# A change to a kernel

A Trainium2 kernel in raw Bass. Each change is traced through the code before it is run; then its result is given, and at the end why.

## The inputs

From the reference program:

~~~python
kernel_name = 'mk_conv_preact_d2_conv_nchw384_r2_e15f68'
~~~

The reference program's inputs, by name, type and shape:

~~~text
x: float32 [16, 192, 32, 32]
L0_conv_in_proj_w: float32 [844, 192]
L0_conv_conv_w: float32 [448, 1, 3, 3]
L0_conv_conv_b: float32 [448]
L0_conv_dt_bias: float32 [12]
L0_conv_A_log: float32 [12]
L0_conv_D: float32 [12]
L0_conv_norm_w: float32 [384]
L0_conv_norm_b: float32 [384]
L0_conv_out_proj_w: float32 [192, 384]
L1_conv_W_proj: float32 [416, 192]
L1_conv_b_proj: float32 [416]
L1_conv_A_log: float32 [192, 16]
L1_conv_D: float32 [192]
L1_conv_dt_bias: float32 [192]
L1_conv_W_out: float32 [192, 192]
L1_conv_b_out: float32 [192]
~~~

## The kernel

This version passes the check below. Parts that the changes do not touch are left out, as marked.

~~~python
from contextlib import ExitStack
import concourse.bass as bass
from concourse import mybir
ALU = mybir.AluOpType
ACT = mybir.ActivationFunctionType
F32 = mybir.dt.float32
BF16 = mybir.dt.bfloat16
AX_X = mybir.AxisListType.X
P = 128
B, C, H, W = 16, 192, 32, 32
L = H * W
Q = 128
NCH = L // Q
CB_ = C - P
GROUP = 6
GEPS = 1e-5
LEPS = 1e-5
DI = 384
NS = 32
NH = 12
HD = 32
XM = DI // P
CONVD = DI + 2 * NS
PROJ0 = 2 * DI + 2 * NS + NH
ZD = DI + NH
HPB = 4
NRB = NH // HPB
MASKED = -1e30
S1 = 16
PROJ1 = 2 * C + 2 * S1
BLK = 32
SG = P // BLK
NG = S1 // SG
NB = C // BLK
WB = P // BLK
HALF = L // 2
CPH = HALF // Q
HU = NG * NB
UNITS = 2 * HU
SLOTS = UNITS
FILLS = 9
FILL_AT = (4, 4, 5, 5, 6, 6, 6, 7, 7)
CONV_UNITS = ((0, 0), (0, 1), (1, 0), (1, 1), (3, 0), (2, 0), (2, 1))
NCONV = len(CONV_UNITS)
BC_UNIT = 4
CONV_AT = (9, 9, 10, 10, 11, 12, 12)
STORE_AT = ((0, 8), (1, 9), (3, 10), (2, 11))
STAGED_FILLS = (2, 4, 9, 6)
IM_AT = (10, 10, 11, 12, 12, 13, 13)
IM_SLOTS = 3
CONV_BANKS = (6, 7, 6, 7, 5, 6, 7)
PW = W + 1
NBLK = CONVD // BLK
IMROWS = 18
IML = IMROWS * PW
STAGE = (H + 2) * PW + 2
BSTAGE = IML + 2
def evacuated(u):
    return u - (u > BC_UNIT)
SSD_AT = 14
SSD_LAST = 9
PRE_AT = SSD_AT + 2 * (NCH - 1) + SSD_LAST
P1_AT = (4, 4, 5, 8, 9, 10)
END_AT = (37, 10)
END_STEPS = 4
COL_DB, COL_D, COL_BC = C, 2 * P, 2 * C
WCOLS = 2 * C + 2 * S1
PIECE = (0, 2)
MID = 1
P1_TILES = (("dA", 0), ("BC", 0), ("xA", 0), ("xdB", 0), ("xdB", 1), ("dA", 1), ("xA", 1), ("BC", 1))
K_BC, K_XA, K_MID, K_D2, K_X2 = 2, 3, 5, 6, 7
K_ALL = len(P1_TILES)
BC_STORE_AT, MID_STORE_AT, LAST_STORE_AT = 5, 6, 8
SLOTS_DU, DRING, WRING, HRING, CRING = 4, 3, 2, 3, 6
LEAD = 3
BATCH = 4
BATCHES = UNITS // BATCH
HALF_BATCHES = HU // BATCH
WIDE = NG * WB
WIDE_BATCHES = WIDE // BATCH
def unit(i):
    p = i % HU
    if p < WIDE:
        return p // WB, p % WB
    return (p - WIDE) // (NB - WB), WB + (p - WIDE) % (NB - WB)
def last_of_group(i0, g):
    return i0 + WIDE + (NB - WB) * (g + 1) - 1
def block_load(i):
    return i // HU * NB + unit(i)[1]
LOADS = 2 * NB
FIRST_USE = [min(i for i in range(UNITS) if block_load(i) == j) for j in range(LOADS)]
LAST_USE = [max(i for i in range(UNITS) if block_load(i) == j) for j in range(LOADS)]
class Signal:
    def __init__(self, sem, per_image):
        self.sem, self.per_image = sem, per_image
    def at(self, n, k):
        return n * self.per_image + k
class Steps:
    def __init__(self, eng, raised, n):
        self.eng, self.raised, self.n, self.done = eng, raised, n, 0
    def __call__(self, ins):
        self.done += 1
        ins.then_inc(self.raised.sem, 1)
        self.eng.wait_ge(self.raised.sem, self.raised.at(self.n, self.done))
def build(nc, scratch, x_d, inw_d, cw_d, cb_d, dtb_d, alog0_d, d0_d, nw_d, nb_d, outw_d,
          wp_d, bp_d, alog1_d, d1_d, dtb1_d, wo_d, bo_d, out_d):
    with ExitStack() as ctx:
        def sb(name, shape, dt=F32):
            return ctx.enter_context(nc.sbuf_tensor(name, shape, dt))
        def sem(name):
            return ctx.enter_context(nc.semaphore(name))
        def sig(name, per_image):
            return Signal(sem(name), per_image)
        bank = [ctx.enter_context(nc.psum_tensor(f"bank{i}", [P, 512], F32)) for i in range(8)]
        B_GATE, B_OUT, B_YSUM = 0, 1, 2
        B_XY, B_CBT, B_STATE = 3, 4, 5
        B_LAST = ((6, 7), (0, 1))
        FILL_BANKS = (3, 4, 5)
        B_CSUM = 3
        ROW_BANKS = (6, 6, 7)
        P1_BANKS = (3, 4, 5, 6, 7, 0, 5, 6)
        ident = sb("ident", [P, P])
        identb = sb("identb", [P, P], BF16)
        upper = sb("upper", [P, P])
        ones = sb("ones", [P, P])
        maskneg = sb("maskneg", [P, P], BF16)
        sel = sb("sel", [P, BLK])
        ga = sb("ga", [P, 43 * GROUP])
        gb = sb("gb", [P, 43 * GROUP])
        neghalf = sb("neghalf", [P, 2])
        wt0a = sb("wt0a", [P, PROJ0])
        wt0b = sb("wt0b", [P, PROJ0])
        wo0 = sb("wo0", [P, XM, 2 * P])
        wt1a = sb("wt1a", [P, WCOLS])
        wt1b = sb("wt1b", [P, WCOLS])
        wo1a = sb("wo1a", [P, C])
        wo1b = sb("wo1b", [P, C])
        diag1a = sb("diag1a", [P, P])
        diag1b = sb("diag1b", [P, P])
        cwx = sb("cwx", [3 * BLK, NBLK, 3])
        wcv = sb("wcv", [3 * BLK, NBLK * 3, BLK])
        cb = sb("cb", [P, XM + 1])
        dtb = sb("dtb", [P, NH])
        aneg0 = sb("aneg0", [P, NH])
        dcol = sb("dcol", [P, XM])
        diagd = sb("diagd", [P, XM, P])
        nwc = sb("nwc", [P, XM])
        nbc = sb("nbc", [P, XM])
        aneg1 = sb("aneg1", [P, NG * NB])
        d1c = sb("d1c", [P, 2])
        boc = sb("boc", [P, 2])
        xa = sb("xa", [P, L])
        xb = sb("xb", [CB_, L])
        xna = sb("xna", [P, L])
        xnb = sb("xnb", [P, L])
        st = sb("st", [P, 2, 2, 6])
        mv = sb("mv", [P, 2, 2])
        spare = sb("spare", [P, 1])
        gm = sb("gm", [P, 2])
        gd = sb("gd", [P, 2])
        gq = sb("gq", [P, 2])
        gv = sb("gv", [P, 2])
        gr = sb("gr", [P, 2])
        stage = [sb(f"stage{k}", [P, STAGE]) for k in range(2)]
        bcst = sb("bcst", [P, BSTAGE])
        xs = [sb(f"xs{m}", [P, L]) for m in range(XM)]
        bs = sb("bs", [P, L])
        cs_ = sb("cs_", [P, L])
        dtx = sb("dtx", [P, NCH, NH])
        dte = sb("dte", [P, NCH, NH])
        dtl = sb("dtl", [P, NCH, NH])
        dtu = sb("dtu", [P, NCH, NH])
        dt0 = sb("dt0", [P, NCH, NH])
        da0 = sb("da0", [P, NCH, NH])
        csum = sb("csum", [P, 2, NCH, NH])
        lndt = dtl
        ncs = sb("ncs", [P, NCH, NH])
        cexp = sb("cexp", [P, 2, NCH, NH])
        wend = sb("wend", [P, NCH, NH])
        cbt = sb("cbt", [P, 2, Q])
        state = sb("state", [P, DI])
        lst = sb("lst", [P, 2, 6])
        lmv = sb("lmv", [P, 2, 2])
        lve = sb("lve", [P, 2])
        lrs = sb("lrs", [P, 2])
        ssd = sb("ssd", [P, 2 * NH * Q + 2 * (DI + P) + 4 * 2 * DI])
        at = [0]
        def part(n):
            at[0] += n
            return ssd[:, at[0] - n:at[0]]
        att = part(2 * NH * Q).rearrange("p (a h q) -> p a h q", a=2, q=Q)
        xtok = part(2 * (DI + P)).rearrange("p (a d) -> p a d", a=2)
        xw = part(2 * DI).rearrange("p (a d) -> p a d", a=2)
        yint = part(2 * DI).rearrange("p (a d) -> p a d", a=2)
        y0 = part(2 * DI).rearrange("p (a d) -> p a d", a=2)
        yzt = part(2 * DI).rearrange("p (a m q) -> p a m q", a=2, q=Q)
        im = ssd[:, 0:IM_SLOTS * 4 * IML].rearrange("p (s k d) -> p s k d", k=4, d=IML)
        x1a = [sb(f"x1a{p}", [P, L]) for p in range(2)]
        x1b = [sb(f"x1b{p}", [CB_, L]) for p in range(2)]
        xcm = sb("xcm", [P, 3, HALF])
        bcrep = sb("bcrep", [P, NG, 2, HALF])
        delta = sb("delta", [P, 3, HALF])
        u1 = sb("u1", [P, 3, HALF])
        durep = sb("durep", [P, SLOTS_DU, 2, HALF])
        dec = sb("dec", [P, DRING, HALF])
        wr = sb("wr", [P, WRING, HALF])
        bcm = ssd[0:2 * S1, 12 * HALF:14 * HALF].rearrange("p (h t) -> p h t", h=2)
        kept = scratch.rearrange("a w c l -> a (w c l)").rearrange("a (h c k t) -> a h c k t", h=2, c=C, k=2)
        bc_d = nc.dram_tensor("bc_rows", (2, S1, 2, HALF), F32, kind="Internal").ap()
        staged_d = nc.dram_tensor("staged", (XM + 1, P, STAGE), F32, kind="Internal").ap()
        hst = sb("hst", [P, HRING, HALF])
        carry = sb("carry", [P, HU])
        hc = sb("hc", [P, CRING, HALF])
        y1a = sb("y1a", [P, HALF])
        y1b = sb("y1b", [P, HALF])
        attv = ssd[:, 0:2 * NH * Q]
        sp_e = attv[:, 0:3 * HALF].rearrange("p (c d) -> p c d", d=HALF)
        sp_l = attv[:, 3 * HALF:6 * HALF].rearrange("p (c d) -> p c d", d=HALF)
        s_const = sem("constants_made")
        s_pool = sem("pool_constants")
        s_wload = sem("weights_loaded")
        s_wps = sem("weight_transposed")
        s_wev = sem("weight_copied")
        s_prep = sem("weights_prepared")
        x_loaded = sig("x_loaded", 32)
        stats_ready = sig("stats_ready", 4)
        gmean_ps = sig("gmean_ps", 2)
        gdev_ready = sig("gdev_ready", 2)
        gvar_ps = sig("gvar_ps", 2)
        gve_ready = sig("gve_ready", 2)
        grstd_ready = sig("grstd_ready", 2)
        xn_ready = sig("xn_ready", 4)
        fill_ps = sig("fill_ps", FILLS)
        fill_copied = sig("fill_copied", FILLS)
        im_landed = [sig(f"im_landed{k}", 16 * 3 * len(range(k, NCONV, IM_SLOTS))) for k in range(IM_SLOTS)]
        staged_out = [sig(f"staged_out{m}", 16) for m in range(XM + 1)]
        conv_ps = sig("conv_ps", NCONV)
        conv_done = sig("conv_done", NCONV - 1)
        silu_done = sig("silu_done", 2 * XM + 4)
        dtx_ready = sig("dtx_ready", 1)
        dte_ready = sig("dte_ready", 1)
        dtl_ready = sig("dtl_ready", 1)
        da_ready = sig("da_ready", 1)
        cs_ps = sig("cs_ps", 1)
        csum_ready = sig("csum_ready", 1)
        lndt_ready = sig("lndt_ready", 1)
        ncs_ready = sig("ncs_ready", 1)
        cexp_ready = sig("cexp_ready", 1)
        wexp_ready = sig("wexp_ready", 1)
        wend_ready = sig("wend_ready", 1)
        xt_ps = sig("xt_ps", NCH)
        xt_copied = sig("xt_copied", NCH)
        cb_ps = sig("cb_ps", NCH)
        cbt_copied = sig("cbt_copied", NCH)
        row_ps = sig("row_ps", NCH * NRB)
        row_exp = sig("row_exp", NCH * NRB)
        att_ready = sig("att_ready", 2 * NCH)
        xw_ready = sig("xw_ready", NCH - 1)
        state_ps = sig("state_ps", NCH - 1)
        inter_ps = sig("inter_ps", NCH - 1)
        state_ready = sig("state_ready", NCH - 1)
        yint_ready = sig("yint_ready", NCH - 1)
        y_ps = sig("y_ps", NCH)
        y0_ready = sig("y0_ready", NCH)
        lve_ready = sig("lve_ready", NCH)
        lrs_ready = sig("lrs_ready", NCH)
        ynorm_ready = sig("ynorm_ready", NCH)
        yt_ps = sig("yt_ps", NCH)
        yt_made = sig("yt_made", NCH)
        z_ps = sig("z_ps", NCH)
        gated = sig("gated", NCH)
        o0_ps = sig("o0_ps", NCH)
        x1_ready = sig("x1_ready", 2 * NCH)
        p1_ps = sig("p1_ps", K_ALL)
        p1_copied = sig("p1_copied", K_ALL)
        spe_ready = sig("spe_ready", 3)
# ... lines 277 to 290 left out
        hc_ready = sig("hc_ready", UNITS)
        y_sum_ps = sig("y_sum_ps", BATCHES)
        y1_copied = sig("y1_copied", 4)
        x1_ps = sig("x1_ps", 4)
# ... lines 295 to 302 left out
        def bc(ap, shape):
            return ap.to_broadcast(shape)
        def chunk_at(s, stage):
            c, odd = divmod(s - SSD_AT - stage, 2)
            return c if not odd and 0 <= c < NCH else -1
        def passes(eng, run):
            run(-1, 1, False, False, True)
            run(0, 0, True, False, True)
            with eng.Fori(0, (B - 2) // 2) as i:
                run(2 * i + 1, 1, True, True, True)
                run(2 * i + 2, 0, True, True, True)
            run(B - 1, 1, True, True, False)
            run(B, 0, False, True, False)
# ... lines 316 to 355 left out
            def load(dst, src):
                sp.dma_start(dst, src, allow_slow_non_contiguous=True).then_inc(s_wload, 16)
                n[0] += 1
            def load_x(k):
                sp.dma_start(xa[:, :], x_d[k, 0:P, :]).then_inc(x_loaded.sem, 16)
                sp.dma_start(xb[:, :], x_d[k, P:C, :]).then_inc(x_loaded.sem, 16)
# ... lines 362 to 399 left out
            def keep(par, which, src, piece, done):
                if piece == MID:
                    for h in range(2):
                        sp.dma_start(kept[par, h, P:C, which, :],
                                     src[h * CB_:(h + 1) * CB_, MID, :]).then_inc(done.sem, 16)
                else:
                    h = piece // 2
                    sp.dma_start(kept[par, h, 0:P, which, :], src[:, piece, :]).then_inc(done.sem, 16)
            def keep_rows(h):
                for w in range(2):
                    sp.dma_start(bc_d[h, :, w, :], bcm[w * S1:(w + 1) * S1, h, :]).then_inc(kept_bc.sem, 16)
            def read_block(j, par):
                hf, k = divmod(j, NB)
                src = kept[par, hf, k * BLK:(k + 1) * BLK, :, :].rearrange("d k t -> d (k t)").unsqueeze(0)
                dst = durep[:, j % SLOTS_DU, :, :].rearrange("p k t -> p (k t)")
                sp.dma_start(dst, bc(src, [SG, BLK, 2 * HALF])).then_inc(du_read[j % SLOTS_DU].sem, 16)
            def read_rows(hf, g):
                src = bc_d[hf, SG * g:SG * (g + 1), :, :].rearrange("n w t -> n (w t)").unsqueeze(1)
                dst = bcrep[:, g, :, :].rearrange("p w t -> p (w t)")
                sp.dma_start(dst, bc(src, [SG, BLK, 2 * HALF])).then_inc(bc_read[g].sem, 16)
# ... lines 420 to 452 left out
            def store_staged(n, m):
                sp.wait_ge(fill_copied.sem, fill_copied.at(n, STAGED_FILLS[m]))
                src, w = (stage[m % 2], STAGE) if m < XM else (bcst, BSTAGE)
                sp.dma_start(staged_d[m, :, 0:w], src[:, :]).then_inc(staged_out[m].sem, 16)
# ... lines 457 to 517 left out
        def _(pool):
            done = [0]
            def made_before(ins):
                done[0] += 1
                ins.then_inc(s_pool, 1)
                pool.wait_ge(s_pool, done[0])
# ... lines 524 to 558 left out
            def group_rstd(n, g):
                pool.wait_ge(gve_ready.sem, gve_ready.at(n, g + 1))
                nc.gpsimd.tensor_tensor(gr[:, :], gv[:, :], neghalf[:, :], ALU.pow).then_inc(grstd_ready.sem, 1)
            def scaled_x(n, c):
                pool.wait_ge(xt_copied.sem, xt_copied.at(n, c + 1))
                if c == 0:
                    pool.wait_ge(wend_ready.sem, wend_ready.at(n, 1))
                if c >= 2:
                    pool.wait_ge(state_ps.sem, state_ps.at(n, c - 1))
                nc.gpsimd.tensor_tensor(xw[:, c % 2, :].rearrange("p (h d) -> p h d", d=HD),
                                        xtok[:, c % 2, 0:DI].rearrange("p (h d) -> p h d", d=HD),
                                        bc(wend[:, c, :].unsqueeze(2), [P, NH, HD]), ALU.mult).then_inc(xw_ready.sem, 1)
            def attention(n, c, h0, h1):
                pool.wait_ge(row_exp.sem, row_exp.at(n, NRB * c + h1 // HPB))
                pool.wait_ge(cbt_copied.sem, cbt_copied.at(n, c + 1))
                a = att[:, c % 2, h0:h1, :]
                nc.gpsimd.tensor_tensor(a, a, bc(cbt[:, c % 2, :].unsqueeze(1), [P, h1 - h0, Q]),
                                        ALU.mult).then_inc(att_ready.sem, 1)
            def layer_rstd(n, c):
                pool.wait_ge(lve_ready.sem, lve_ready.at(n, c + 1))
                nc.gpsimd.tensor_tensor(lrs[:, c % 2:c % 2 + 1], lve[:, c % 2:c % 2 + 1], neghalf[:, 0:1],
                                        ALU.pow).then_inc(lrs_ready.sem, 1)
# ... lines 581 to 596 left out
            def second_half(n, s, par):
                for piece in (MID, 2):
                    if s == piece + 1:
                        pool.wait_ge(delta_ready.sem, delta_ready.at(n, piece + 1))
                        pool.wait_ge(p1_copied.sem, p1_copied.at(n, (K_MID, K_X2)[piece - 1]))
                        nc.gpsimd.tensor_tensor(u1[:, piece, :], delta[:, piece, :], xcm[:, piece, :], ALU.mult).then_inc(u1_later.sem, 1)
            def states_by_c(n, i, prev):
                hf, (g, k) = i // HU, unit(i)
                pool.wait_ge(scanned.sem, scanned.at(n, i + 1))
                if k == 0:
                    pool.wait_ge(bc_read[g].sem, bc_read[g].at(n, 16 * (hf + 1)))
                if i == last_of_group(0, 0):
                    pool.wait_ge(kept_bc.sem, kept_bc.at(n, 16 * 4))
                if i >= CRING or prev:
                    pool.wait_ge(y_sum_ps.sem, y_sum_ps.at(n, (i - CRING) // BATCH + 1))
                nc.gpsimd.tensor_tensor(hc[:, i % CRING, :], hst[:, i % HRING, :], bcrep[:, g, 1, :],
                                        ALU.mult).then_inc(hc_ready.sem, 1)
            def run(b, par, scan, end, first):
                for s in range(SLOTS if scan or first else 2):
                    if s < 2:
                        if end:
                            states_by_c(b - 1, UNITS - 2 + s, False)
                    elif scan:
                        states_by_c(b, s - 2, end)
                    if scan:
                        second_half(b, s, par)
                    if first:
                        first_block(b + 1, s)
            passes(pool, run)
        @block.scalar
        def _(act):
# ... lines 628 to 638 left out
            def staged(t, r0):
                return t[:, r0 * PW + 1:r0 * PW + 1 + 16 * PW].rearrange("p (r w) -> p r w", w=PW)[:, :, 0:W]
            def copy_conv(n, u):
                m, h = CONV_UNITS[u]
                act.wait_ge(conv_ps.sem, conv_ps.at(n, u + 1))
                nc.scalar.activation(xs[m][:, h * HALF:(h + 1) * HALF], bank[CONV_BANKS[u]][:, :], ACT.Identity,
                                     bias=cb[:, m:m + 1]).then_inc(conv_done.sem, 1)
# ... lines 646 to 662 left out
            def exp_rows(n, c, r):
                act.wait_ge(row_ps.sem, row_ps.at(n, NRB * c + r + 1))
                if r == 0 and c == 0:
                    act.wait_ge(ncs_ready.sem, ncs_ready.at(n, 1))
                if r == 0 and c >= 2:
                    act.wait_ge(y_ps.sem, y_ps.at(n, c - 1))
                for k in range(HPB):
                    h = HPB * r + k
                    ins = nc.scalar.activation(att[:, c % 2, h, :], bank[ROW_BANKS[r]][:, k * Q:(k + 1) * Q], ACT.Exp,
                                               bias=ncs[:, c, h:h + 1])
                ins.then_inc(row_exp.sem, 1)
# ... lines 674 to 752 left out
            def softplus_parts(n, h, step):
                cc = slice(h, h + 1)
                act.wait_ge(p1_copied.sem, p1_copied.at(n, (1, K_MID, K_D2)[h]))
                act.wait_ge(y_ps.sem, y_ps.at(n, NCH))
                step(nc.scalar.activation(sp_e[:, cc, :], delta[:, cc, :], ACT.Abs))
                nc.scalar.activation(sp_e[:, cc, :], sp_e[:, cc, :], ACT.Exp, scale=-1.0).then_inc(spe_ready.sem, 1)
                act.wait_ge(spe_ready.sem, spe_ready.at(n, h + 1))
                nc.scalar.activation(sp_l[:, cc, :], sp_e[:, cc, :], ACT.Ln, bias=1.0).then_inc(spl_ready.sem, 1)
            def second_half(n, s, par, step):
                if s == 0:
                    softplus_parts(n, MID, step)
                for k in range(K_MID, K_ALL):
                    if s == k - K_MID:
                        copy_projected(n, k, False)
                if s == 1:
                    softplus_parts(n, 2, step)
            def decay(n, i, prev):
                (g, k), j = unit(i), block_load(i)
                if i == FIRST_USE[j]:
                    read = du_read[j % SLOTS_DU]
                    act.wait_ge(read.sem, read.at(n, 16 * (j // SLOTS_DU + 1)))
                if i >= DRING or prev:
                    act.wait_ge(scanned.sem, scanned.at(n, i - DRING + 1))
                nc.scalar.activation(dec[:, i % DRING, :], durep[:, j % SLOTS_DU, 0, :], ACT.Exp,
                                     scale=aneg1[:, g * NB + k:g * NB + k + 1]).then_inc(decay_ready.sem, 1)
            def copy_wide(n, hf):
                act.wait_ge(y_sum_ps.sem, y_sum_ps.at(n, HALF_BATCHES * hf + WIDE_BATCHES))
                nc.scalar.copy(y1a[:, :], bank[B_YSUM][:, :]).then_inc(y1_copied.sem, 1)
            def copy_rest(n, hf):
                r = slice(hf * CB_, (hf + 1) * CB_)
                act.wait_ge(y_sum_ps.sem, y_sum_ps.at(n, HALF_BATCHES * (hf + 1)))
                nc.scalar.copy(y1b[r, :], bank[B_YSUM][r, :]).then_inc(y1_copied.sem, 1)
            def finish(n, s, h, par):
                j = s - END_AT[h]
                t = slice(h * HALF, (h + 1) * HALF)
                if j == 1:
                    act.wait_ge(o1_ps.sem, o1_ps.at(n, 2 * h + 1))
                    nc.scalar.activation(x1a[par][:, t], bank[B_LAST[h][0]][:, :], ACT.Identity,
                                         bias=boc[:, 0:1]).then_inc(out_ready.sem, 1)
                if j == 3:
                    act.wait_ge(o1_ps.sem, o1_ps.at(n, 2 * h + 2))
                    nc.scalar.activation(x1b[par][:, t], bank[B_LAST[h][1]][0:CB_, :], ACT.Identity,
                                         bias=boc[0:CB_, 1:2]).then_inc(out_ready.sem, 1)
            def run(b, par, scan, end, first):
                step = Steps(act, act_steps, b + 1)
                mid_step = Steps(act, act_mid_steps, b)
                for s in range(SLOTS if scan or first else END_AT[1] + END_STEPS):
                    if scan:
                        decay(b, s, end)
                    if scan:
                        second_half(b, s, par, mid_step)
                    if first:
                        first_block(b + 1, s, step, 1 - par, scan, end)
                    if scan:
                        if 2 <= s < HU + 2:
                            act.wait_ge(scanned.sem, scanned.at(b, s - 1))
                            nc.scalar.copy(carry[:, s - 2:s - 1], hst[:, (s - 2) % HRING, HALF - 1:HALF]).then_inc(carried.sem, 1)
                        for hf in range(2):
                            if s == hf * HU + BATCH * WIDE_BATCHES + 2:
                                copy_wide(b, hf)
                        if s == HU + 2:
                            copy_rest(b, 0)
                    if end:
                        if s == 2:
                            copy_rest(b - 1, 1)
                        finish(b - 1, s, 1, 1 - par)
                    if scan:
                        finish(b, s, 0, par)
                    if first:
                        silu(b + 1, s)
                assert not first or step.done == ACT_STEPS, step.done
# ... lines 824 to 841 left out
            def channel_stats(t, k, n, h):
                return nc.vector.bn_stats(st[0:n, k, h, :], t[:, h * HALF:(h + 1) * HALF])
            def channel_moments():
                nc.vector.memset(spare[:, :], 0.0)
                nc.vector.bn_aggr(mv[:, 0, :], st[:, 0, :, :].rearrange("p a s -> p (a s)")).then_inc(stats_ready.sem, 1)
                nc.vector.bn_aggr(mv[0:CB_, 1, :], st[0:CB_, 1, :, :].rearrange("p a s -> p (a s)")).then_inc(stats_ready.sem, 1)
            def group_deviation(n, g, step):
                dve.wait_ge(gmean_ps.sem, gmean_ps.at(n, g + 1))
                step(nc.vector.tensor_scalar(gm[:, :], bank[3][:, 0:2], 1.0 / GROUP, None, ALU.mult))
                step(nc.vector.tensor_tensor(gd[:, :], mv[:, :, 0], gm[:, :], ALU.subtract))
                step(nc.vector.tensor_tensor(gd[:, :], gd[:, :], gd[:, :], ALU.mult))
                nc.vector.tensor_tensor(gq[:, :], gd[:, :], mv[:, :, 1], ALU.add).then_inc(gdev_ready.sem, 1)
            def group_variance(n, g):
                dve.wait_ge(gvar_ps.sem, gvar_ps.at(n, g + 1))
                nc.vector.tensor_scalar(gv[:, :], bank[4][:, 0:2], 1.0 / GROUP, GEPS, ALU.mult, ALU.add).then_inc(gve_ready.sem, 1)
            def normalise_groups(n, g, ta, tb):
                dve.wait_ge(grstd_ready.sem, grstd_ready.at(n, g + 1))
                nc.vector.tensor_scalar(xna[:, :], ta, gm[:, 0:1], gr[:, 0:1], ALU.subtract, ALU.mult).then_inc(xn_ready.sem, 1)
                nc.vector.tensor_scalar(xnb[0:CB_, :], tb, gm[0:CB_, 1:2], gr[0:CB_, 1:2],
                                        ALU.subtract, ALU.mult).then_inc(xn_ready.sem, 1)
            def softplus(v, e, l, u, out, step):
                step(nc.vector.tensor_scalar(u, e, 1.0, None, ALU.add))
                step(nc.vector.scalar_tensor_tensor(u, u, -1.0, e, ALU.add, ALU.subtract))
                step(nc.vector.tensor_tensor(u, l, u, ALU.subtract))
                return nc.vector.scalar_tensor_tensor(out, v, 0.0, u, ALU.max, ALU.add)
            def carry_state(n, c, step):
                sv = state[0:NS, :].rearrange("p (h d) -> p h d", d=HD)
                dve.wait_ge(state_ps.sem, state_ps.at(n, c + 1))
                if c == 0:
                    nc.vector.tensor_copy(state[0:NS, :], bank[B_STATE][0:NS, 0:DI]).then_inc(state_ready.sem, 1)
                    return
                step(nc.vector.tensor_tensor(sv, sv, bc(cexp[0:NS, 1, c, :].unsqueeze(2), [NS, NH, HD]), ALU.mult))
                nc.vector.tensor_tensor(state[0:NS, :], state[0:NS, :], bank[B_STATE][0:NS, 0:DI], ALU.add).then_inc(state_ready.sem, 1)
            def from_state(n, c):
                dve.wait_ge(inter_ps.sem, inter_ps.at(n, c))
                nc.vector.tensor_tensor(yint[:, c % 2, :].rearrange("p (h d) -> p h d", d=HD),
                                        bank[B_STATE][:, 0:DI].rearrange("p (h d) -> p h d", d=HD),
                                        bc(cexp[:, 0, c, :].unsqueeze(2), [P, NH, HD]), ALU.mult).then_inc(yint_ready.sem, 1)
# ... lines 880 to 894 left out
            def normalise(n, c):
                dve.wait_ge(lrs_ready.sem, lrs_ready.at(n, c + 1))
                nc.vector.tensor_scalar(y0[:, c % 2, :], y0[:, c % 2, :], lmv[:, c % 2, 0:1], lrs[:, c % 2:c % 2 + 1],
                                        ALU.subtract, ALU.mult).then_inc(ynorm_ready.sem, 1)
            def gate(n, c):
                dve.wait_ge(yt_made.sem, yt_made.at(n, c + 1))
                dve.wait_ge(z_ps.sem, z_ps.at(n, c + 1))
                yz = yzt[:, c % 2, :, :].rearrange("p m q -> p (m q)")
                nc.vector.tensor_tensor(yz, yz, bank[B_GATE][:, 0:DI], ALU.mult).then_inc(gated.sem, 1)
            def residual(n, c, par):
                dve.wait_ge(o0_ps.sem, o0_ps.at(n, c + 1))
                t = slice(c * Q, (c + 1) * Q)
                nc.vector.tensor_tensor(x1a[par][:, t], bank[B_OUT][:, 0:Q], xa[:, t], ALU.add).then_inc(x1_ready.sem, 1)
                nc.vector.tensor_tensor(x1b[par][:, t], bank[B_OUT][0:CB_, Q:2 * Q], xb[:, t], ALU.add).then_inc(x1_ready.sem, 1)
# ... lines 909 to 986 left out
            def softplus_piece(n, h, step):
                cc = slice(h, h + 1)
                dve.wait_ge(spl_ready.sem, spl_ready.at(n, h + 1))
                d = delta[:, cc, :]
                softplus(d, sp_e[:, cc, :], sp_l[:, cc, :], u1[:, cc, :], d, step).then_inc(delta_ready.sem, 1)
# ... lines 992 to 1005 left out
            def scan_unit(n, i, prev):
                hf, g = i // HU, i % HU
                dve.wait_ge(decay_ready.sem, decay_ready.at(n, i + 1))
                dve.wait_ge(w_made.sem, w_made.at(n, i + 1))
                if i >= HRING or prev:
                    dve.wait_ge(hc_ready.sem, hc_ready.at(n, i - HRING + 1))
                    if HRING <= i < HU + HRING:
                        dve.wait_ge(carried.sem, carried.at(n, i - HRING + 1))
                if hf:
                    dve.wait_ge(carried.sem, carried.at(n, g + 1))
                nc.vector.tensor_tensor_scan(hst[:, i % HRING, :], dec[:, i % DRING, :], wr[:, i % WRING, :],
                                             carry[:, g:g + 1] if hf else 0.0, ALU.mult, ALU.add).then_inc(scanned.sem, 1)
            def run(b, par, scan, end, first):
                step = Steps(dve, dve_steps, b + 1)
                mid_step = Steps(dve, dve_mid_steps, b)
                for s in range(SLOTS if scan or first else END_AT[1] + END_STEPS):
                    if first:
                        first_block_soon(b + 1, s, step, 1 - par, scan, end)
                    if s == 0:
                        if end:
                            scan_unit(b - 1, UNITS - 1, False)
                    elif scan:
                        scan_unit(b, s - 1, end)
                    if scan:
                        inputs(b, s, end)
                        for piece in (MID, 2):
                            if s == piece:
                                softplus_piece(b, piece, mid_step)
                    if first:
                        first_block_later(b + 1, s, step, 1 - par, end)
                assert not first or step.done == DVE_STEPS, step.done
            passes(dve, run)
        @block.tensor
        def _(pe):
# ... lines 1040 to 1047 left out
            def mm(out, lhsT, rhs, start, stop):
                return nc.tensor.matmul(out, lhsT, rhs, start=start, stop=stop, skip_group_check=True)
            def group_sum(out, stats):
                for m in range(2):
                    mm(out[:, m:m + 1], ga[:, m * P:(m + 1) * P], stats[0], True, False)
                    ins = mm(out[:, m:m + 1], gb[:, m * P:(m + 1) * P], stats[1], False, True)
                return ins
            def group_means(n, g):
                pe.wait_ge(stats_ready.sem, stats_ready.at(n, 2 * g + 2))
                group_sum(bank[3], (mv[:, 0, 0:1], mv[:, 1, 0:1])).then_inc(gmean_ps.sem, 1)
            def group_variances(n, g):
                pe.wait_ge(gdev_ready.sem, gdev_ready.at(n, g + 1))
                group_sum(bank[4], (gq[:, 0:1], gq[:, 1:2])).then_inc(gvar_ps.sem, 1)
# ... lines 1061 to 1086 left out
                m, h = CONV_UNITS[u]
                slot = u % IM_SLOTS
                if u == BC_UNIT:
                    pe.wait_ge(fill_copied.sem, fill_copied.at(n, FILLS))
                elif u >= 2:
                    pe.wait_ge(conv_done.sem, conv_done.at(n, evacuated(u) - 1))
                if u in (1, 3):
                    m2 = {1: XM, 3: 2}[u]
                    pe.wait_ge(staged_out[m2].sem, staged_out[m2].at(n, 16))
                pe.wait_ge(im_landed[slot].sem, im_landed[slot].at(n, 16 * 3 * (u // IM_SLOTS + 1)))
                for y in range(3):
                    for k in range(4):
                        blk = 4 * m + k if m < XM else 4 * XM + k % 2
                        v = im[0:3 * BLK, slot, k, y * PW:y * PW + 16 * PW].rearrange("p (r w) -> p r w", w=PW)[:, :, 0:W]
                        o = bank[CONV_BANKS[u]][k * BLK:(k + 1) * BLK, :].rearrange("p (r w) -> p r w", w=W)
                        ins = mm(o, wcv[:, 3 * blk + y, :], v, y == 0, y == 2)
                ins.then_inc(conv_ps.sem, 1)
            def rows(n, c, r):
                ps = bank[ROW_BANKS[r]]
                for k in range(HPB):
                    h = HPB * r + k
                    nc.tensor.matmul(ps[:, k * Q:(k + 1) * Q], bc(csum[:, 0, c, h:h + 1], [P, P]), ident[:, :],
                                     start=(k == 0), stop=False, is_transpose=True, skip_group_check=True)
                mm(ps[:, :].rearrange("p (h q) -> p h q", q=Q), identb[:, :],
                   bc(maskneg[:, :].unsqueeze(1), [P, HPB, Q]), False, True).then_inc(row_ps.sem, 1)
            def transposed_x(n, c):
                t = slice(c * Q, (c + 1) * Q)
                if c == CPH:
                    pe.wait_ge(silu_done.sem, silu_done.at(n, 2 * XM + 4))
                if c >= 2:
                    pe.wait_ge(y0_ready.sem, y0_ready.at(n, c - 1))
                for m in range(XM):
                    nc.tensor.transpose(bank[B_XY][:, m * P:(m + 1) * P], xs[m][:, t], ident[:, :])
                nc.tensor.transpose(bank[B_XY][:, DI:DI + P], bs[:, t], ident[:, :]).then_inc(xt_ps.sem, 1)
            def b_by_c(n, c):
                t = slice(c * Q, (c + 1) * Q)
                if c >= 1:
                    pe.wait_ge(cbt_copied.sem, cbt_copied.at(n, c))
                if c >= 3:
                    pe.wait_ge(yt_made.sem, yt_made.at(n, c - 2))
                mm(bank[B_CBT][:, 0:Q], bs[:, t], cs_[:, t], True, True).then_inc(cb_ps.sem, 1)
            def own_state(n, c):
                pe.wait_ge(xw_ready.sem, xw_ready.at(n, c + 1))
                if c >= 1:
                    pe.wait_ge(yint_ready.sem, yint_ready.at(n, c))
                mm(bank[B_STATE][:, 0:DI], xtok[:, c % 2, DI:DI + P], xw[:, c % 2, :], True, True).then_inc(state_ps.sem, 1)
            def from_state(n, c):
                pe.wait_ge(state_ready.sem, state_ready.at(n, c))
                mm(bank[B_STATE][:, 0:DI], cs_[:, c * Q:(c + 1) * Q], state[:, :], True, True).then_inc(inter_ps.sem, 1)
            def chunk_output(n, c):
                t = slice(c * Q, (c + 1) * Q)
                if c < NCH - 1:
                    pe.wait_ge(xt_copied.sem, xt_copied.at(n, c + 2))
                else:
                    pe.wait_ge(y0_ready.sem, y0_ready.at(n, c))
                for m in range(XM):
                    mm(bank[B_XY][:, m * P:(m + 1) * P], xs[m][:, t], diagd[:, m, :], m == 0, False)
                pe.wait_ge(att_ready.sem, att_ready.at(n, 2 * (c + 1)))
                for h in range(NH):
                    ins = mm(bank[B_XY][:, h * HD:(h + 1) * HD], att[:, c % 2, h, :],
                             xtok[:, c % 2, h * HD:(h + 1) * HD], False, h == NH - 1)
                ins.then_inc(y_ps.sem, 1)
            def transposed_y(n, c):
                pe.wait_ge(ynorm_ready.sem, ynorm_ready.at(n, c + 1))
                if c + 2 < NCH:
                    pe.wait_ge(cbt_copied.sem, cbt_copied.at(n, c + 3))
                else:
                    pe.wait_ge(yt_made.sem, yt_made.at(n, c))
                for m in range(XM):
                    ins = nc.tensor.transpose(bank[B_CBT][:, (m + 1) * Q:(m + 2) * Q],
                                              y0[:, c % 2, m * P:(m + 1) * P], ident[:, :])
                ins.then_inc(yt_ps.sem, 1)
            def gate(n, c):
                t = slice(c * Q, (c + 1) * Q)
                if c >= 1:
                    pe.wait_ge(gated.sem, gated.at(n, c))
                for m in range(XM):
                    o = bank[B_GATE][:, m * Q:(m + 1) * Q]
                    mm(o, wt0a[:, m * P:(m + 1) * P], xna[:, t], True, False)
                    ins = mm(o, wt0b[:, m * P:(m + 1) * P], xnb[:, t], False, True)
                ins.then_inc(z_ps.sem, 1)
            def projected(n, c):
                pe.wait_ge(gated.sem, gated.at(n, c + 1))
                if c >= 1:
                    pe.wait_ge(x1_ready.sem, x1_ready.at(n, 2 * c))
                for m in range(2):
                    for j in range(XM):
                        ins = mm(bank[B_OUT][:, m * Q:(m + 1) * Q], wo0[:, j, m * P:(m + 1) * P], yzt[:, c % 2, j, :],
                                 j == 0, j == XM - 1)
                ins.then_inc(o0_ps.sem, 1)
            def first_block(n, s, again):
                if s == 1:
                    if again is not None:
                        pe.wait_ge(p1_copied.sem, p1_copied.at(n - 1, K_MID))
                    group_means(n, 0)
                if s == 2:
                    group_variances(n, 0)
                for k, at in enumerate(FILL_AT):
                    if s == at:
                        if k == 0 and again is not None:
                            pe.wait_ge(p1_copied.sem, p1_copied.at(n - 1, K_ALL))
                        fill(n, k)
                for u, at in enumerate(CONV_AT):
                    if s == at:
                        conv(n, u)
                if s == 11:
                    pe.wait_ge(da_ready.sem, da_ready.at(n, 1))
                    pe.wait_ge(fill_copied.sem, fill_copied.at(n, FILLS))
                    w = NCH * NH
                    mm(bank[B_CSUM][:, 0:w], upper[:, :], da0[:, :, :].rearrange("p c h -> p (c h)"), True, True)
                    mm(bank[B_CSUM][:, w:2 * w], ones[:, :], da0[:, :, :].rearrange("p c h -> p (c h)"), True, True).then_inc(cs_ps.sem, 1)
                c = chunk_at(s, 0)
                if c >= 0:
                    if c == 0:
                        pe.wait_ge(silu_done.sem, silu_done.at(n, XM + 4))
                        pe.wait_ge(csum_ready.sem, csum_ready.at(n, 1))
                        pe.wait_ge(conv_done.sem, conv_done.at(n, NCONV - 1))
                    b_by_c(n, c)
                    if c >= 1:
                        pe.wait_ge(row_exp.sem, row_exp.at(n, NRB * c - 1))
                    rows(n, c, 0)
                for stage, job in ((2, own_state), (6, gate), (8, projected), (0, transposed_x)):
                    c = chunk_at(s, stage)
                    if c >= 0 and (stage != 2 or c < NCH - 1):
                        job(n, c)
                c = chunk_at(s, 1)
                if c >= 0:
                    if c >= 1:
                        from_state(n, c)
                    pe.wait_ge(row_exp.sem, row_exp.at(n, NRB * c + 1))
                    rows(n, c, 1)
                for stage, job in ((3, chunk_output), (5, transposed_y)):
                    if chunk_at(s, stage) >= 0:
                        job(n, chunk_at(s, stage))
                if c >= 0:
                    if c >= 1:
                        pe.wait_ge(row_exp.sem, row_exp.at(n, NRB * c))
                    rows(n, c, 2)
                if s == PRE_AT + 1:
                    group_means(n, 1)
                if s == PRE_AT + 2:
                    group_variances(n, 1)
                for k in range(len(P1_AT)):
                    if s == PRE_AT + P1_AT[k]:
                        if k == 0:
                            pe.wait_ge(xn_ready.sem, xn_ready.at(n, 4))
                        if k == 3 and again is not None:
                            pe.wait_ge(out_ready.sem, out_ready.at(n - 1, 2))
                        project(n, k)
            def project(n, k):
                what, h = P1_TILES[k]
                o = bank[P1_BANKS[k]]
                c0, w = {"xA": (0, P), "xdB": (P, P), "dA": (COL_D, P), "BC": (COL_BC, 2 * S1)}[what]
                t = slice(h * HALF, (h + 1) * HALF)
                mm(o[0:w, :], wt1a[:, c0:c0 + w], xna[:, t], True, False)
                mm(o[0:w, :], wt1b[:, c0:c0 + w], xnb[:, t], False, True).then_inc(p1_ps.sem, 1)
            def second_half(n, s):
                if s == 0:
                    pe.wait_ge(p1_copied.sem, p1_copied.at(n, K_XA))
                    project(n, K_D2)
                if s == 1:
                    pe.wait_ge(p1_copied.sem, p1_copied.at(n, K_MID - 1))
                    project(n, K_X2)
            def start_rest(n, hf):
                r = slice(hf * CB_, (hf + 1) * CB_)
                pe.wait_ge(y1_copied.sem, y1_copied.at(n, 2 * hf + 1))
                pe.wait_ge(p1_copied.sem, p1_copied.at(n, K_MID))
                mm(bank[B_YSUM][r, :], diag1b[:, r], xcm[:, MID, :], True, False)
            def sum_states(n, k, prev):
                hf, kk = k // HALF_BATCHES, k % HALF_BATCHES
                if kk == 0:
                    if hf or prev:
                        pe.wait_ge(y1_copied.sem, y1_copied.at(n, 2 * hf))
                    pe.wait_ge(p1_copied.sem, p1_copied.at(n, (K_XA, K_X2)[hf]))
                    mm(bank[B_YSUM][:, :], diag1a[:, :], xcm[:, PIECE[hf], :], True, False)
                pe.wait_ge(hc_ready.sem, hc_ready.at(n, BATCH * (k + 1)))
                for i in range(BATCH * k, BATCH * (k + 1)):
                    g, blk = unit(i)
                    r0 = BLK * blk if blk < WB else hf * CB_ + BLK * (blk - WB)
                    ins = mm(bank[B_YSUM][r0:r0 + BLK, :], sel[:, :], hc[:, i % CRING, :], False, g == NG - 1)
                ins.then_inc(y_sum_ps.sem, 1)
            def finish(n, s, h, par):
                j = s - END_AT[h]
                if not 0 <= j < END_STEPS:
                    return
                r = slice(h * CB_, (h + 1) * CB_)
                t = slice(h * HALF, (h + 1) * HALF)
                m, late = divmod(j, 2)
                w, x1 = (P, CB_)[m], (x1a, x1b)[m]
                c = slice(m * P, m * P + w)
                o = bank[B_LAST[h][m]][0:w, :]
                if not late:
                    mm(o, ident[0:w, 0:w], x1[par][:, t], True, False).then_inc(x1_ps.sem, 1)
                else:
                    pe.wait_ge(x1_ps.sem, x1_ps.at(n, 2 * h + m + 1))
                    pe.wait_ge(y1_copied.sem, y1_copied.at(n, 2 * (h + 1)))
                    mm(o, wo1a[:, c], y1a[:, :], False, False)
                    mm(o, wo1b[r, c], y1b[r, :], False, True).then_inc(o1_ps.sem, 1)
            def run(b, par, scan, end, first):
                for s in range(SLOTS if scan or first else END_AT[1] + END_STEPS):
                    if s == 2:
                        if end:
                            sum_states(b - 1, BATCHES - 1, False)
                    elif scan and s > 2 and (s - 2) % BATCH == 0:
                        sum_states(b, (s - 2) // BATCH - 1, end)
                    for hf in range(2):
                        if scan and s == hf * HU + WIDE + 3:
                            start_rest(b, hf)
                    if end:
                        if scan and s == END_AT[1]:
                            pe.wait_ge(p1_copied.sem, p1_copied.at(b, K_ALL))
                        finish(b - 1, s, 1, 1 - par)
                        if s == SSD_AT + 5:
                            pe.wait_ge(out_ready.sem, out_ready.at(b - 1, 4))
                    if scan:
                        if first and s == END_AT[0]:
                            pe.wait_ge(row_exp.sem, row_exp.at(b + 1, NRB * NCH))
                        finish(b, s, 0, par)
                        second_half(b, s)
                    if first:
                        first_block(b + 1, s, end if scan else None)
            passes(pe, run)
EXP_LN = "natural_log_exp_and_others"
NLOADS = 63
PREPS = 9
DVE_STEPS = 39
ACT_STEPS = 2
DVE_MID_STEPS = 6
ACT_MID_STEPS = 2
FILL_TILES = {0: (0, 0), 1: (0, 1), 2: (1, 0), 3: (1, 1), 7: (2, 0), 8: (2, 1)}
SILU_AT = (13, 19)
TINY = 1.1754944e-38
_INS = [("x", (B, C, L)), ("L0_conv_in_proj_w", (PROJ0, C)), ("L0_conv_conv_w", (CONVD, 9)),
        ("L0_conv_conv_b", (CONVD,)), ("L0_conv_dt_bias", (NH,)), ("L0_conv_A_log", (NH,)),
        ("L0_conv_D", (NH,)), ("L0_conv_norm_w", (DI,)), ("L0_conv_norm_b", (DI,)),
        ("L0_conv_out_proj_w", (C, DI)), ("L1_conv_W_proj", (PROJ1, C)), ("L1_conv_b_proj", (PROJ1,)),
        ("L1_conv_A_log", (C, S1)), ("L1_conv_D", (C,)), ("L1_conv_dt_bias", (C,)),
        ("L1_conv_W_out", (C, C)), ("L1_conv_b_out", (C,))]
def kernel(**inputs):
    import numpy as _np
    import concourse.bacc as _bacc
    from concourse import mybir as _mybir
    from concourse.bass_utils import run_bass_kernel_spmd as _run
    nc = _bacc.Bacc("TRN2", target_bir_lowering=False, num_devices=1)
    arrays, args = {}, []
    for name, shape in _INS:
        a = _np.ascontiguousarray(inputs[name]).reshape(shape)
        arrays[f"in_{name}_dram"] = a
        args.append(nc.dram_tensor(f"in_{name}_dram", shape, _mybir.dt.from_np(a.dtype), kind="ExternalInput").ap())
    args.append(nc.dram_tensor("out_0_dram", (B, C, L), _mybir.dt.float32, kind="ExternalOutput").ap())
    scratch = nc.dram_tensor("scratch", (2, 2, C, L), _mybir.dt.float32, kind="Internal").ap()
    build(nc, scratch, *args)
    r = _run(nc, [arrays], core_ids=[0])
    return r.results[0]["out_0_dram"].reshape(B, C, H, W)
~~~

## The check

Each version is built for the chip and then run in the instruction-level simulator with its race detector on. The run must end, and the outputs must be finite and agree with the reference within bounds. A version can fail by a data race, a semaphore race, a deadlock, NaN or inf, wrong values, a read of memory that it has not written, or a refusal by the build. The simulator fills memory that was never written with NaN and refuses most reads of bytes that still belong to an earlier tile. The race detector takes semaphore waits and drains, with what follows from them, as order. Queue order serves between TensorE's matmuls and transposes, except in the row-tile case below; on another engine it does not order a compute instruction's write after an earlier compute instruction's read, whatever the distance. It also counts as data races, when nothing orders them, two engines on one PSUM bank and 32-partition quadrant, reads included; two matmuls from different row tiles of one tiling mode into one bank and quadrant; and two Pool instructions in which different Q7 cores both read or both write the same 16 partitions, the cores being counted from each operand's start partition. A wait on an engine's compute instruction covers its earlier compute instructions. Most reads of SBUF or PSUM bytes last written under another tensor's name are refused, padding included.

## Change 1, to the kernel above

~~~diff
--- before.py
+++ after.py
@@ -73,7 +73,7 @@
 BC_STORE_AT, MID_STORE_AT, LAST_STORE_AT = 5, 6, 8
 SLOTS_DU, DRING, WRING, HRING, CRING = 4, 3, 2, 3, 6
 LEAD = 3
-BATCH = 4
+BATCH = 2
 BATCHES = UNITS // BATCH
 HALF_BATCHES = HU // BATCH
 WIDE = NG * WB
~~~

### Trace

1. The diff has one hunk: `BATCH = 4` becomes `BATCH = 2`. Derived constants, with NG = 4, NB = 6, WB = 4, HU = 24, UNITS = SLOTS = 48, WIDE = 16: BATCHES goes 12 → 24, HALF_BATCHES 6 → 12, WIDE_BATCHES 4 → 8. It touches `y_sum_ps = sig("y_sum_ps", BATCHES)`, PE's `sum_states` and its schedule, Pool's `states_by_c` wait on the `hc` ring (CRING = 6), ACT's `copy_wide` and `copy_rest`, and bank B_YSUM = 1. No shape or allocation printed depends on it.

2. Pool's ring wait: `y_sum_ps.at(n, (i - CRING) // BATCH + 1)`. At i = 6 it asks for 1, and batch 0 reads units 0 and 1, so slot 0 is free. At i = 25 it asks for 19//2+1 = 10, and batch 9 covers units 18 and 19, including slot 25 % 6 = 1's old unit 19. At i = 47 it asks for 21, and batch 20 covers units 40 and 41. The formula names the right batch for the reused slot, so the ring is not overwritten early.

3. ACT's copies. `copy_wide` fires at `hf * HU + BATCH * WIDE_BATCHES + 2`, which stays 18 and 42. It waits for 8 and 20 batches. PE issues batch k at s where `(s - 2) // BATCH - 1 == k`, so k = 7 comes at s = 18 and k = 19 at s = 42. `copy_rest(b, 0)` at s = 26 waits for 12, and k = 11 comes at PE's s = 26. These three are supplied.

4. PE order around the bank: does `start_rest` still fall between the wide and narrow batches? It runs at s = 19 and s = 43. Half 0: k = 7 (units 14, 15) at s = 18, then the rest, then k = 8 (units 16, 17) at s = 20. Half 1: k = 12 opens at s = 28 and waits for y1_copied 2, raised by the copies just counted; k = 19 at 42, rest at 43, k = 20 at 44. The order stands, and units 2k and 2k+1 never mix wide with narrow because 16 and 40 are even.

5. Lag: batch k at slot s = 2k+4 needs `hc_ready` 2k+2, hence unit 2k+1 = s-3, produced by Pool at its slot s-1. Before, batch k at s = 4k+6 needed unit 4k+3, also s-3. The waits are denser with the same lag. Several other bodies (inputs, first_block_later, traffic) are left out, so nothing is claimed about hidden waits here.

6. The end of the pass: are all 24 batches issued? The lines are `if s == 2: if end: sum_states(b - 1, BATCHES - 1, False)` and `elif scan and s > 2 and (s - 2) % BATCH == 0: sum_states(b, (s - 2) // BATCH - 1, end)`, with s in range(48). With BATCH = 4 the last slot is s = 46, giving k = 10, and the next pass issues k = 11: 12 in all. With BATCH = 2 the last slot is again s = 46, giving k = 21. Batch 22 would need s = 48, which does not exist. The next pass issues only k = 23. Units 44 and 45 are never summed, and `ins.then_inc(y_sum_ps.sem, 1)` runs 23 times for image 0.

7. Consequence in pass b = 1. ACT at s = 2 runs `copy_rest(0, 1)`, waiting for `y_sum_ps.at(0, HALF_BATCHES * 2)` = 24. The count is 23 after k = 23. Could image 1's first batch supply the 24th? PE at s = 4 runs `sum_states(1, 0, True)`, which first does `pe.wait_ge(y1_copied.sem, y1_copied.at(n, 2 * hf))` = 4. Image 0's y1_copied increments are copy_wide 0, copy_rest 0, copy_wide 1 and copy_rest 1; the fourth is the very instruction ACT cannot reach. PE waits for ACT and ACT waits for PE.

8. Other sources: the only printed increment of `y_sum_ps` is in `sum_states`. Pool stalls too: unit 4 of image 1 asks for (4-6)//2+1 = 0, that is 24. Unit 2 asks for 23, met by batch 23, which itself waited for `hc_ready` 48, so Pool's rewrite of the unsummed slots 2 and 3 is ordered after their earlier writes. No data race shows up ahead of the stall.

9. Weighing: the missing narrow batch would also make image 0's values wrong, but `copy_rest(0, 1)` stops before they can reach the output. The PE–ACT cycle is certain on every schedule, at the start of the second scanning pass. The forecast is a deadlock.

Verdict before the run: it deadlocks (chance of passing: 2 in 100).

### Result

The version deadlocked.

~~~text
DeadlockException: Deadlock detected!
simulate(): machine quiescent with 6 timeline(s) still parked — deadlock:
  Core 0: ACT waits for PE, PE waits for ACT.
  The program has branches, so an instruction said to be still to come may never run.
  Core 0: ACT is stuck at I-3371 (TensorCopy, kernel.py:784): y_sum_ps (Sem184) is 23 and must be >= 24. PE I-9896 (Matmult, kernel.py:1049) adds 1 on each pass of its loop, and PE is stuck in that loop at I-9909; 69 more instructions would add to it.
  Core 0: PE is stuck at I-9909 (EventSemaphore, just before kernel.py:1049): y1_copied (Sem185) is 3 and must be >= 4. ACT I-3371 (TensorCopy, kernel.py:784) would add 1, but ACT is stuck at it; 12 more instructions would add to it.
  Core 0: SP is stuck at I-328 (DMACopy, kernel.py:456): fill_copied (Sem115) is 18 and must be >= 20. ACT I-3394 (TensorCopy, kernel.py:661) would add 1, but comes 10 instructions after I-3371, where ACT is stuck; 17 more instructions would add to it.
  Core 0: DVE is stuck at I-6096 (EventSemaphore, just before kernel.py:1016): decay_ready (Sem180) is 51 and must be >= 52. ACT I-3311 (Activation, kernel.py:776) adds 1 on each pass of its loop, and ACT is stuck in that loop at I-3371; 143 more instructions would add to it.
  Core 0: PL is stuck at I-1405 (EventSemaphore, just before kernel.py:612): scanned (Sem181) is 51 and must be >= 52. DVE I-5963 (TensorScalarPtr, kernel.py:1016) adds 1 on each pass of its loop, and DVE is stuck in that loop at I-6096; 144 more instructions would add to it.
~~~

## Trying a fix

Steps 6 and 7 found this fault: ACT's y_sum_ps wait has 23 of 24, PE's y1_copied wait has 3 of 4, because batch 22 is never issued. PE's carried-over branch has to issue every batch whose slot falls past SLOTS, in unit order.

~~~diff
--- before.py
+++ after.py
@@ -1285,7 +1285,7 @@
             def run(b, par, scan, end, first):
                 for s in range(SLOTS if scan or first else END_AT[1] + END_STEPS):
-                    if s == 2:
-                        if end:
-                            sum_states(b - 1, BATCHES - 1, False)
+                    if s <= 2:
+                        if end and (s - 2) % BATCH == 0:
+                            sum_states(b - 1, BATCHES - 1 + (s - 2) // BATCH, False)
                     elif scan and s > 2 and (s - 2) % BATCH == 0:
                         sum_states(b, (s - 2) // BATCH - 1, end)
~~~

Batch 22 now comes at slot 0 of the next pass and batch 23 at slot 2, so y_sum_ps reaches 24 per image. Batch 22 needs hc_ready 46, which Pool raises at its slot 47 of the previous pass, so no cycle appears. The last pass also has slots 0 and 2. The remaining risk is a y_sum_ps wait in left-out lines that still carries an old batch count; the derived constants make that unlikely. Chance of passing: 87 in 100.

The patched version passed the check.

The run confirms the cure: batches 22 and 23 are both issued, in unit order, and batches of two stay. The patched version passed, though it was not run on a chip. It adds no wait beyond those inside `sum_states` and gives up no part of the change. The forecast's word on left-out `y_sum_ps` waits was a guess. Issuing batch 22 at s = 47 of the scanning pass is another place, untried.

## Why change 1 failed

The deciding rule comes from the code: an increment that never executes cannot meet a wait. Before the change the end of the pass was written for one leftover batch, and with `BATCH = 4` exactly one was left, k = 11, which `sum_states(b - 1, BATCHES - 1, False)` issued. A chip would hang as well, since the Trainium skill's page on debugging hangs lists unsatisfiable semaphore waits among the causes.

The trace in hindsight. The forecast was right. Step 6 decided it by counting the issued batches, and step 7 closed the cycle.

Step 8 is false where it has Pool stall because "unit 4 of image 1 asks for (4-6)//2+1 = 0, that is 24". Pool is parked one unit earlier, at unit 3, on `scanned` 51 against 52. ACT stopped after `decay(1, 2)`, so `decay_ready` is 51, and DVE cannot scan unit 3.

Step 1 is false in "bank B_YSUM = 1": the kernel has `B_GATE, B_OUT, B_YSUM = 0, 1, 2`. The forecast does not rest on it.

The patched version does sum units 44 and 45, the narrow batch that step 9 calls missing, since it issues batch 22; wrong values were not seen in a run. Step 5 left unseen bodies open, and the verdict does not rest on them.

To carry over. When a batch size changes in a loop whose last batches are issued in the next pass, list the batch indices that the loop and the drain issue, and compare them with the count that the consumers wait for.
